# A change to a kernel

A Trainium2 kernel in Tile. Each change is traced through the code before it is run; then its result is given, and at the end why.

## The inputs

From the reference program:

~~~python
kernel_name = 'mk_perceiver_d1_seqx_r2_0d6eca'
~~~

The reference program's inputs, by name, type and shape:

~~~text
x: float32 [1, 256, 512]
ctx_1024: float32 [1, 25088, 512]
L0_xattn_Wq: float32 [512, 512]
L0_xattn_bq: float32 [512]
L0_xattn_Wk: float32 [512, 512]
L0_xattn_bk: float32 [512]
L0_xattn_Wv: float32 [512, 512]
L0_xattn_bv: float32 [512]
L0_attn_w_in: float32 [1536, 512]
L0_attn_kernel_offsets: float32 [16, 16]
L0_attn_kernel_amplitudes: float32 [16, 16]
L0_attn_kernel_sharpness: float32 [16, 16]
L0_ffn_Wg: float32 [512, 8]
L0_ffn_W1: float32 [8, 512, 1024]
L0_ffn_W2: float32 [8, 512, 1024]
L0_ffn_W3: float32 [8, 1024, 512]
~~~

## The kernel

This version passes the check below. Parts that the changes do not touch are left out, as marked.

~~~python
import math
from contextlib import ExitStack
import concourse.bass as bass
import concourse.tile as tile
from concourse import mybir
from concourse.masks import make_identity
F32 = mybir.dt.float32
FR = mybir.dt.float32r
F16 = mybir.dt.float16
BF16 = mybir.dt.bfloat16
U16 = mybir.dt.uint16
I32 = mybir.dt.int32
# ... lines 13 to 15 left out
PSUM = bass.MemoryType.PSUM
DRAM = bass.MemoryType.DRAM
D = 512
P = 128
SB = 896
# ... lines 21 to 26 stand in the diff
    mv = pool.tile([P, 2], F32, tag="ln_mv", name="ln_mv")
    if st is None:
        st = pool.tile([P, 6], F32, tag="ln_st", name="ln_st")
        nc.vector.bn_stats(st, x)
    nc.vector.bn_aggr(mv, st)
    rs = pool.tile([P, 1], F32, tag="ln_rs", name="ln_rs")
    nc.scalar.activation(rs, mv[:, 1:2], AF.Sqrt, bias=eps[:, 0:1])
    nc.vector.reciprocal(rs, rs)
    nc.vector.tensor_scalar(out, x, mv[:, 0:1], rs[:, 0:1], op0=ALU.subtract, op1=ALU.mult)
def xattn(nc, tc, a, xb, nsb, eps, idf, rd, ctp, nxt):
    KL, VL, CL, XL, ML = 4, 4, 12, 3, 2
    ctx16 = a["ctx_1024"][0].bitcast(U16).rearrange("(n two) d -> two n d", two=2)
    with ExitStack() as ctx:
        w = ctx.enter_context(tc.tile_pool(name="w", bufs=1))
        dram = ctx.enter_context(tc.tile_pool(name="qd", bufs=1, space=DRAM))
        sb = ctx.enter_context(tc.tile_pool(name="xa", bufs=2))
        ps = ctx.enter_context(tc.tile_pool(name="xa_ps", bufs=1, space=PSUM))
        qd = dram.tile([P, 8, 2, P], F32, name="qd")
        wk = w.tile([P, 2, 4, D], FR, name="wk")
        wv = w.tile([P, 2, 4, D], FR, name="wv")
        bk = w.tile([P, 4], F32, name="bk")
        bq = w.tile([P, 4], F32, name="bq")
        qs = w.tile([P, 8, 2, P], FR, name="qs")
        wraw = ctp.tile([P, 3, 4, D], F32, tag="ct", bufs=2, name="wraw")
# ... lines 51 to 54 left out
        def psum():
            return ps.tile([P, 512], F32, tag="kv", bufs=3, name="kv_ps")
        def small():
            return sb.tile([P, D], F32, tag="v", bufs=15, name="small")
        def transposed(name, emit):
            for dt in range(4):
                p = ps.tile([P, 512], F32, tag="kv", bufs=3, name="tp")
                for et in range(4):
                    nc.tensor.transpose(p[:, et * P:et * P + P],
                                        wraw[:, WI[name], et, dt * P:dt * P + P], idf)
                emit(dt, p)
        def split_to(dst):
            def emit(dt, p):
                nc.scalar.copy(dst[:, 0, dt, :], p)
# ... lines 69 to 77 left out
        def setup_q():
# ... lines 79 to 81 left out
            xh = [small() for _ in range(2)]
            for i in range(2):
                layernorm(nc, sb, xb[:, i, :], xh[i], eps)
            wq = [small() for _ in range(4)]
            transposed("L0_xattn_Wq", lambda dt, p: (nc.vector.tensor_copy if dt % 2 else nc.scalar.copy)(wq[dt], p))
            xt = [small() for _ in range(2)]
            for i in range(2):
                p = ps.tile([P, 512], F32, tag="kv", bufs=3, name="tp")
                for dt in range(4):
                    nc.tensor.transpose(p[:, dt * P:dt * P + P], xh[i][:, dt * P:dt * P + P], idf)
# ... lines 92 to 94 left out
            st = [[sb.tile([P, 2, 2, P], FR, tag="v", bufs=15, name="st") for _ in range(2)] for _ in range(2)]
            for et in range(4):
                p = ps.tile([P, 512], F32, tag="kv", bufs=3, name="q_ps")
                for dt in range(4):
                    nc.tensor.matmul(p[:, :256], lhsT=wq[dt][:, et * P:et * P + P],
                                     rhs=xt[dt // 2][:, 256 * (dt % 2):256 * (dt % 2) + 256],
                                     start=(dt == 0), stop=(dt == 3))
                qf = sb.tile([P, HALF], F32, tag="klo", bufs=2, name="qf")[:, :256]
                nc.vector.tensor_scalar(qf, p[:, :256], -0.125, bq[:, et:et + 1], op0=ALU.mult, op1=ALU.add)
                for i in range(2):
                    d = st[i][et // 2][:, et % 2]
                    f = qf[:, i * P:i * P + P]
                    nc.scalar.copy(d[:, 0, :], f)
# ... lines 108 to 119 left out
        NU = 16 * nsb
        units = [(u // (8 * nsb), (u // 8) % nsb, u % 8) for u in range(NU)]
        planes = {}
        xs = {}
        cts = {}
        tk = {}
        vt = {}
# ... lines 127 to 134 left out
        def ct_load(n):
            g, r = n // (2 * nsb), n % (2 * nsb)
            x = sb.tile([P, 8, HALF], U16, tag="x16", bufs=1, name="x16")
            nc.sync.dma_start_transpose(x, ctx16[g, r * HALF:r * HALF + HALF, :])
            xs[n] = x
        def ct_move(n):
            x = xs.pop(n)
            pl = sb.tile([P, 2, 4, HALF], U16, tag="pl16", bufs=2, name="pl16")
# ... lines 143 to 146 left out
        def ct_words(n, k):
            s, half = n // 2, n % 2
            if half == 0 and k == 0:
                cts[s] = ctp.tile([P, 2, 4, SB], FR, tag="ct", bufs=2, name="ct")
            pl = planes[n]
            c32 = sb.tile([P, HALF], F32, tag="c32", bufs=2, name="c32")
# ... lines 153 to 155 left out
            if k == 3:
                del planes[n]
            return cts[s][:, :, k, half * HALF:half * HALF + HALF], c32
        def ct_hi(c, c32):
            nc.scalar.copy(c[:, 0], c32)
        def ct_lo(c, c32):
            nc.vector.tensor_sub(c[:, 1], c32, c[:, 0].bitcast(F32))
        def k_mm(m, half):
            s, et = m // 4, m % 4
            if half == 0:
                tk[2 * m] = sb.tile([P, SB], FR, tag="tk", bufs=4, name="tk")
                tk[2 * m + 1] = sb.tile([P, SB], FR, tag="tk", bufs=4, name="tk")
            c = cts[s]
            h0 = half * HALF
            p = ps.tile([P, 512], F32, tag="kv", bufs=3, name="kps")[:, :HALF]
            n = 0
            for dt in range(4):
                for wi, ci in ((0, 0), (0, 1), (1, 0)):
                    nc.tensor.matmul(p, lhsT=wk[:, wi, dt, et * P:et * P + P],
                                     rhs=c[:, ci, dt, h0:h0 + HALF],
# ... lines 176 to 178 left out
        def k_out(m, half, p):
            et = m % 4
            h0 = half * HALF
            ta = tk[2 * m][:, h0:h0 + HALF]
            tb = tk[2 * m + 1][:, h0:h0 + HALF]
            hi = sb.tile([P, HALF], FR, tag="khi", bufs=2, name="khi")
            lo = sb.tile([P, HALF], FR, tag="klo", bufs=2, name="klo")
            nc.scalar.activation(hi, p, AF.Identity, bias=bk[:, et:et + 1])
            nc.vector.scalar_tensor_tensor(lo, p, bk[:, et:et + 1], hi.bitcast(F32),
                                           op0=ALU.add, op1=ALU.subtract)
# ... lines 189 to 191 left out
        def v_mm(gidx, k):
            s, g = gidx // 2, gidx % 2
            c = cts[s]
            p = ps.tile([P, 512], F32, tag="kv", bufs=3, name="vps")[:, :256]
# ... lines 196 to 203 left out
        def v_out(gidx, k, p):
            v = sb.tile([P, 4, 2, 64], FR, tag="v", bufs=15, name="v")
            vt[(gidx, k)] = v
            p = p.rearrange("p (h e) -> p h e", h=4)
            nc.scalar.copy(v[:, :, 0, :], p)
            nc.vector.tensor_sub(v[:, :, 1, :], p, v[:, :, 0, :].bitcast(F32))
# ... lines 210 to 216 stand in the diff
                                     rhs=t[:, half * HALF:half * HALF + HALF],
                                     start=(i == 0), stop=(i == 1))
            if (g, s) == (0, nsb - 1):
                nc.sync.dma_start(qs[:, j].bitcast(F32), qd[:, j])
            return p
        def s_max(u, p):
# ... lines 223 to 229 stand in the diff
                nc.vector.tensor_scalar(nm, mx, PSHIFT, negm[j][:, 0:1], op0=ALU.add, op1=ALU.min)
            old, negm[j] = negm.get(j), nm
            return old, nm
        def s_exp(u, p, old, nm):
            g, s, j = units[u]
            if s > 0:
                al = sb.tile([P, 1], F32, tag="al", bufs=6, name="al")
                nc.scalar.activation(al, old, AF.Exp, bias=nm[:, 0:1], scale=-1.0)
                alpha[u] = al
            pt = sb.tile([P, 2, HALF], F32, tag="p", bufs=1, name="p")
            rs = sb.tile([P, 1], F32, tag="rs", bufs=6, name="rs")
            nc.scalar.activation(pt, p, AF.Exp, bias=nm[:, 0:1], scale=-1.0, accum_out=rs)
# ... lines 242 to 252 left out
        def pt_cast(u, part):
            pq = Pt[u]
            if part == 0:
                PT[u] = sb.tile([P, NT, 2, P], FR, tag="pt", bufs=1, name="pt")
            k0, k1 = ((0, 4), (4, 7))[part]
            nc.scalar.copy(PT[u][:, k0:k1].rearrange("p t i q -> p i t q"), pq[:, :, k0:k1, :])
            if part == 1:
                del Pt[u]
        def av_mm(u):
# ... lines 262 to 270 stand in the diff
                    del vt[(gi, k)]
            return p
        def o_lo(p):
            o1 = sb.tile([P, P], F32, tag="o1", bufs=2, name="o1")
            nc.scalar.copy(o1, p[:, 128:256])
# ... lines 276 to 283 stand in the diff
            g, s, j = units[u]
            if (s, j) == (0, 0):
                accs[g] = sb.tile([P, 8, P], F32, tag="acc", bufs=1, name="acc")
                lsum[g] = sb.tile([P, 8], F32, tag="l", bufs=2, name="l")
            acc, l = accs[g], lsum[g]
            rs = rsum.pop(u)
            if s == 0:
                nc.vector.tensor_copy(acc[:, j, :], p)
                nc.gpsimd.tensor_copy(l[:, j:j + 1], rs)
            else:
                al = alpha.pop(u)
                nc.vector.scalar_tensor_tensor(acc[:, j, :], acc[:, j, :], al[:, 0:1], p,
# ... lines 296 to 316 stand in the diff
            if 0 <= u + 1 < NU:
                sp = s_mm(u + 1)
            if 0 <= u - 1 < NU:
                op = av_mm(u - 1)
            if 0 <= u + 1 < NU:
                om = s_max(u + 1, sp)
            if 0 <= u - 1 < NU:
                o1 = o_lo(op)
            if 0 <= u + 1 < NU:
                pt = s_exp(u + 1, sp, *om)
            if 0 <= u - 1 < NU:
                o_sum(op, o1)
            v = u + CL
            ct = v >= 0 and v // 4 < NH
            if ct:
                c = ct_words(v // 4, v % 4)
                ct_hi(*c)
            if 0 <= u + 1 < NU:
# ... lines 335 to 337 left out
                ct_load(n)
            if ct:
                ct_lo(*c)
            m = (u + KL) // 2
# ... lines 342 to 352 stand in the diff
            if v + ML >= 0 and (v + ML) % 4 == 0 and n < NH:
                ct_move(n)
            gidx, r = (u + VL) // 4, (u + VL) % 4
            if u + VL >= 0 and gidx < NU // 4:
                vs = [v_mm(gidx, 2 * r)]
                if vsplit[r] == 2:
                    v_out(*vs.pop())
                    vs.append(v_mm(gidx, 2 * r + 1))
# ... lines 361 to 387 stand in the diff
            if u == -2:
                setup_q()
                tisa_table(nc, a, lambda shape: sb.tile(shape, F32, tag="ti%d" % shape[-1],
                                                          bufs=3 if shape[-1] == 2 else 1, name="ti"),
                           small, psum, rd)
            slot(u)
        E = mybir.EngineType
# ... lines 395 to 400 stand in the diff
                   allow_small_or_imprecise_dtypes=True)
    off, shp, amp = (small([P, 2]) for _ in range(3))
    for src, dst in (("offsets", off), ("sharpness", shp), ("amplitudes", amp)):
        nc.gpsimd.dma_start(dst, a["L0_attn_kernel_" + src].rearrange("(t h) k -> (h k) t", t=2),
                            allow_slow_non_contiguous=True)
    own = small([P, 8])
    nc.vector.memset(own, 1.0)
    nc.gpsimd.affine_select(out=own, in_=own, pattern=[[-16, 8]], compare_op=ALU.is_ge,
                            fill=0.0, base=0, channel_multiplier=1)
    nc.gpsimd.affine_select(out=own, in_=own, pattern=[[16, 8]], compare_op=ALU.is_ge,
                            fill=0.0, base=15, channel_multiplier=-1)
    sel = small([P, 2, 16])
    nc.vector.memset(sel, 0.0)
    for t in range(2):
        nc.vector.tensor_scalar_mul(sel[:, t, 8 * t:8 * t + 8], own, amp[:, t:t + 1])
# ... lines 416 to 418 left out
    p = psum()[:16]
    for t in range(2):
        e = mid()
        nc.scalar.activation(e, rel, AF.Square, bias=off[:, t:t + 1])
        nc.scalar.activation(e, e, AF.Exp, scale=shp[:, t:t + 1])
        nc.tensor.matmul(p, lhsT=sel[:, t, :], rhs=e, start=(t == 0), stop=(t == 1))
    tab = mid()[:16]
# ... lines 426 to 455 stand in the diff
        self.xk[t], self.xq[t] = small(), small()
        p = psum()
        for dt in range(4):
            nc.tensor.matmul(p[:, dt * P:dt * P + P], lhsT=xh[:, dt * P:dt * P + P], rhs=self.rev,
                             start=True, stop=True)
        nc.vector.tensor_copy(self.xk[t], p)
        p = psum()
# ... lines 463 to 491 stand in the diff
            return ps.tile([P, 512], F32, tag=tag, bufs=bufs, name=tag)
        def small():
            return sb.tile([P, D], F32, tag="tmp", bufs=4, name="tmp")
        bias = {}
        def load_bias(i, g):
            b = bias[i, g] = sb.tile([P, 4, 2, P], F32, tag="bias", bufs=4, name="bias")
            for t in range(2):
                par, at = (1, 0) if i == t else (0, i)
                first = self.rd.offset + 4 * g * D + 256 * par + at
                nc.sync.dma_start(b[:, :, t, :], bass.AP(tensor=self.rd.tensor, offset=first,
                                                         ap=[[1, P], [D, 4], [1, P]]))
        for g in range(4):
            load_bias(0, g)
        rs = gate.sb.tile([P, 2, 16], F32, name="rs")
        scale = float(1.0 / 32.0 ** 0.5)
        def logits(i, hp):
            p = bank().rearrange("p (n j) -> p n j", n=2)
# ... lines 509 to 513 left out
        def soft(i, hp, p):
            lg = sb.tile([P, 2, 256], F32, tag="lg", bufs=4, name="lg_s")
            b = bias[i, hp // 2].rearrange("p h t q -> p h (t q)")[:, 2 * (hp % 2):2 * (hp % 2) + 2, :]
            nc.vector.scalar_tensor_tensor(lg, p, -scale, b, op0=ALU.mult, op1=ALU.subtract)
            mn = sb.tile([P, 2], F32, tag="mn", bufs=4, name="mn")
            nc.vector.tensor_reduce(mn, lg, axis=AX.X, op=ALU.min)
            for n, h in enumerate((2 * hp, 2 * hp + 1)):
                nc.scalar.activation(lg[:, n, :], lg[:, n, :], AF.Exp, bias=mn[:, n:n + 1], scale=-1.0,
                                     accum_out=rs[:, i, h:h + 1])
            return i, hp, lg
        def turn(i, hp, lg):
            pt = bank("pt", 2).rearrange("p (n t q) -> p n t q", n=2, t=2)
            for n in range(2):
                for t in range(2):
                    nc.tensor.transpose(pt[:, n, t, :], lg[:, n, t * P:t * P + P], self.idf)
            pts = sb.tile([P, 2, 2, P], F32, tag="pts", bufs=3, name="pts")
            nc.scalar.copy(pts, pt)
            return i, hp, pts
        def out(i, hp, pts):
            half = hp // 4
            if hp % 4 == 0:
                o[i, half] = bank("o", 2)
# ... lines 536 to 539 left out
        def fin(i, half, t):
            s = slice(256 * half, 256 * half + 256)
            t = t[:, :256].rearrange("p (h d) -> p h d", h=8)
            nc.vector.tensor_mul(t, o[i, half][:, :256].rearrange("p (h d) -> p h d", h=8),
                                 rs[:, i, 8 * half:8 * half + 8].rearrange("p (h u) -> p h u", u=1)
                                 .to_broadcast([P, 8, 32]))
            nc.vector.tensor_add(self.xb[:, i, s], self.xb[:, i, s], t.rearrange("p h d -> p (h d)"))
            gate.stats(i, half)
        o = {}
# ... lines 549 to 567 stand in the diff
                pa.append(soft(*new))
            if n >= 3:
                i, hp, _ = pb[0]
                out(*pb.pop(0))
                if hp % 4 == 3:
                    half = slice(2 * hp - 6, 2 * hp + 2)
                    nc.vector.reciprocal(rs[:, i, half], rs[:, i, half])
                    if (i, hp) != (1, 7):
                        fin(i, hp // 4, small())
                    if (i, hp) == (0, 7):
                        gate.norm(0)
                if i == 1 and hp == 1:
                    gate.logits(0, bank)
                if i == 1 and hp == 3:
                    gate.choose(0)
        self.warm(AF.Sqrt)
        return lambda t: fin(1, 1, t)
class Gate:
    def __init__(self, nc, a, xb, eps, idf, sb):
        self.nc, self.xb, self.eps, self.idf, self.sb = nc, xb, eps, idf, sb
        self.ones = sb.tile([P, P], BF16, name="ones")
        nc.vector.memset(self.ones, 1.0)
        self.before = sb.tile([P, P], BF16, name="before")
        nc.gpsimd.affine_select(out=self.before, in_=self.ones, pattern=[[1, P]], compare_op=ALU.is_gt,
                                fill=0.0, base=0, channel_multiplier=-1)
        self.slot = sb.tile([P, 256], F32, name="slot")
        nc.gpsimd.iota(self.slot, pattern=[[1, 256]], base=1, channel_multiplier=0,
                       allow_small_or_imprecise_dtypes=True)
        self.ex = sb.tile([P, 8], F32, name="ex")
        nc.gpsimd.iota(self.ex, pattern=[[1, 8]], base=0, channel_multiplier=0, allow_small_or_imprecise_dtypes=True)
        self.lower = sb.tile([P, 8, 8], F32, name="lower")
        nc.vector.memset(self.lower, 1.0)
        nc.gpsimd.affine_select(out=self.lower, in_=self.lower,
                                pattern=[[1, 8], [-1, 8]], compare_op=ALU.is_gt,
                                fill=0.0, base=0, channel_multiplier=0)
        self.wg = sb.tile([P, 4, 8], F32, name="wg")
        nc.sync.dma_start(self.wg, a["L0_ffn_Wg"].rearrange("(t p) e -> p t e", p=P))
        self.xh = sb.tile([P, 2, D], F32, name="xh")
        self.xr = sb.tile([P, 2, 2, D], FR, name="xr")
        self.st = {}
        self.lg = sb.tile([P, 2, 8], F32, name="lg")
        self.rank = sb.tile([P, 2, 8], F32, name="rank")
        self.sel = sb.tile([P, 2, 8], BF16, name="sel")
        self.pos = sb.tile([P, 2, 8], F32, name="pos")
        self.oh = [sb.tile([P, 12, P], FR, name=f"oh{i}") for i in range(2)]
    def stats(self, i, half):
        if half == 0:
            self.st[i] = self.sb.tile([P, 2, 6], F32, tag="ln_st2", bufs=2, name="ln_st2")
        self.nc.vector.bn_stats(self.st[i][:, half, :], self.xb[:, i, 256 * half:256 * half + 256])
    def norm(self, i):
        layernorm(self.nc, self.sb, self.xb[:, i, :], self.xh[:, i, :], self.eps, self.st[i])
    def logits(self, i, bank):
        nc = self.nc
        p = bank()
        for dt in range(4):
            nc.tensor.transpose(p[:, dt * P:dt * P + P], self.xh[:, i, dt * P:dt * P + P], self.idf)
        xt = self.sb.tile([P, D], F32, tag="xt", bufs=1, name="xt")
        nc.vector.tensor_copy(xt, p)
        nc.scalar.copy(self.xr[:, 0, i], self.xh[:, i, :])
        nc.gpsimd.tensor_sub(self.xr[:, 1, i], self.xh[:, i, :], self.xr[:, 0, i].bitcast(F32))
        p = bank()
# ... lines 629 to 632 left out
    def choose(self, i):
# ... lines 634 to 636 left out
        own = lg[:, i, :].rearrange("p (e o) -> p e o", o=1).to_broadcast([P, 8, 8])
        oth = lg[:, i, :].rearrange("p (o e) -> p o e", o=1).to_broadcast([P, 8, 8])
        nc.vector.tensor_tensor(gt, oth, own, op=ALU.is_gt)
        nc.vector.tensor_tensor(ge, oth, own, op=ALU.is_ge)
# ... lines 641 to 644 left out
    def number(self, bank):
        nc, sel, sb = self.nc, self.sel, self.sb
        cp = bank()
        nc.tensor.matmul(cp[:, 0:8], lhsT=self.before, rhs=sel[:, 0, :], start=True, stop=True)
        nc.tensor.matmul(cp[:, 8:16], lhsT=self.ones, rhs=sel[:, 0, :], start=True, stop=False)
        nc.tensor.matmul(cp[:, 8:16], lhsT=self.before, rhs=sel[:, 1, :], start=False, stop=True)
        nc.vector.scalar_tensor_tensor(self.pos, cp[:, 0:16].rearrange("p (i e) -> p i e", i=2), 1.0, sel,
                                       op0=ALU.add, op1=ALU.mult)
        cn = bank()
        nc.tensor.matmul(cn[:, 0:8], lhsT=self.ones, rhs=sel[:, 0, :], start=True, stop=False)
        nc.tensor.matmul(cn[:, 0:8], lhsT=self.ones, rhs=sel[:, 1, :], start=False, stop=True)
        for e in range(2):
            self.one_hots(e)
        self.over = sb.tile([P, 8], F32, name="over")
        nc.vector.tensor_single_scalar(self.over, cn[:, 0:8], P + 0.5, op=ALU.is_gt)
    def one_hots(self, t):
        for i in range(2):
            col, at = (self.pos[:, i, t:t + 1], 0) if t < 8 else (self.pos3[:, i, t - 8:t - 7], P)
            self.nc.vector.tensor_scalar(self.oh[i][:, t, :], self.slot[:, at:at + P], col, None, op0=ALU.is_equal)
    def weights(self):
        nc, sb = self.nc, self.sb
# ... lines 666 to 676 left out
    def combine(self):
        nc, s01, w2 = self.nc, self.s01, self.w2
        nc.vector.tensor_scalar_add(w2[:, 0], w2[:, 1], 1.0)
        nc.vector.reciprocal(w2[:, 0], w2[:, 0])
# ... lines 681 to 683 left out
        for i in range(2):
            nc.vector.tensor_scalar_mul(c1, s01[:, 0, i], w2[:, 0, i:i + 1])
            nc.vector.scalar_tensor_tensor(self.comb[:, i, 0:8], s01[:, 1, i], w2[:, 1, i:i + 1], c1,
                                           op0=ALU.mult, op1=ALU.add)
    def places(self):
        nc, sb, over, comb = self.nc, self.sb, self.over, self.comb
# ... lines 690 to 694 left out
        for k in range(3):
            nc.vector.scalar_tensor_tensor(mask[:, k, :], nth, float(k), over, op0=ALU.is_equal, op1=ALU.mult)
        num = sb.tile([P, 4], F32, name="num")
        t3 = sb.tile([P, 3, 8], F32, name="t3")
        nc.vector.tensor_mul(t3, mask, self.ex.rearrange("p (o e) -> p o e", o=1).to_broadcast([P, 3, 8]))
# ... lines 700 to 709 left out
def moe(nc, tc, xb, idf, gate, loaded, at, fin, ps0, done):
    with ExitStack() as ctx:
        sb = ctx.enter_context(tc.tile_pool(name="mo", bufs=1, reuse_waits="tile"))
# ... lines 713 to 716 left out
        fin(sb.tile([P, D], F32, tag="sl", bufs=2, name="tmp"))
        gate.norm(1)
        loaded.split(2, nc.gpsimd)
        gate.logits(1, bank0)
        at.warm(AF.Exp)
        loaded.split(3, nc.gpsimd)
        gate.choose(1)
        gate.number(bank0)
        gate.weights()
        at.warm(AF.Silu)
        done()
        ps = ctx.enter_context(tc.tile_pool(name="mo_ps", bufs=1, space=PSUM, reuse_waits="tile"))
        xr, oh = gate.xr, gate.oh
# ... lines 730 to 738 stand in the diff
                        nc.tensor.matmul(p, lhsT=xr[:, k, i, dt * P:dt * P + P], rhs=oh[i][:, 2 * g:2 * g + 2, :],
                                         start=(i + k == 0), stop=(i + k == 2))
                nc.scalar.copy(xg[g][:, 0, dt, :], p)
                nc.vector.tensor_sub(xg[g][:, 1, dt, :], p, xg[g][:, 0, dt, :].bitcast(F32))
        back = sb.tile([P, 12, 2, P], FR, name="back")
        def turn_back(g):
            p = bank("t", 2).rearrange("p (t i q) -> p t i q", t=2, i=2)
            for k in range(2):
                for i in range(2):
                    nc.tensor.transpose(p[:, k, i, :], oh[i][:, 2 * g + k, :].bitcast(F32), idf)
            nc.scalar.copy(back[:, 2 * g:2 * g + 2], p)
        def places():
            gate.places()
            loaded.numbers = gate.numbers
        def three(p, x, w, first, last):
            for n, (xi, wi) in enumerate(((0, 0), (0, 1), (1, 0))):
                nc.tensor.matmul(p, lhsT=x[xi], rhs=w[wi], start=(first and n == 0), stop=(last and n == 2))
        class Tile:
# ... lines 757 to 763 stand in the diff
                for dt in range(4):
                    three(p, [xg[g][:, k, dt, s:s + P] for k in range(2)], (wh[:, dt, :], wl[:, dt, :]),
                          dt == 0, dt == 3)
                if w == 0:
                    sl = sb.tile([P, D], F32, tag="sl", bufs=2, name="sl")
                    nc.scalar.activation(sl, p, AF.Silu)
# ... lines 770 to 775 stand in the diff
                    nc.tensor.transpose(p[:, k * P:k * P + P], self.u[hh][:, k * P:k * P + P], idf)
                ut = sb.tile([P, 2, D], FR, tag="ut", bufs=2, name="ut")
                nc.scalar.copy(ut[:, 0], p)
                nc.vector.tensor_sub(ut[:, 1], p, ut[:, 0].bitcast(F32))
                self.u[hh] = ut
            def second(self, hh):
                wh, wl = loaded.take(self.t, 2, hh)
                if hh == 0:
                    self.y = bank("y", 1)
                for k in range(4):
                    three(self.y, [self.u[hh][:, n, k * P:k * P + P] for n in range(2)], (wh[:, k, :], wl[:, k, :]),
                          hh + k == 0, hh + k == 4)
                if hh == 1:
                    yr = sb.tile([P, 2, D], FR, tag="yr", bufs=2, name="yr")
                    nc.scalar.copy(yr[:, 0], self.y)
                    nc.vector.tensor_sub(yr[:, 1], self.y, yr[:, 0].bitcast(F32))
                    self.y = yr
            def spread(self):
                for i in range(2):
                    p = bank(f"o{i}", 1)
                    for n in range(2):
                        nc.tensor.matmul(p, lhsT=back[:, self.t, i, :], rhs=self.y[:, n],
                                         start=(n == 0), stop=(n == 1))
                    nc.vector.scalar_tensor_tensor(xb[:, i, :], p, gate.comb[:, i, self.t:self.t + 1], xb[:, i, :],
                                                   op0=ALU.mult, op1=ALU.add)
        def tiles(ts, extra):
# ... lines 802 to 843 stand in the diff
        self.nc, self.a, self.pool = nc, a, pool
        self.order = []
        for ts in (range(9), range(9, 11)):
            for t in ts:
                self.order += [(t, 0, 0), (t, 1, 0)] + [(t - 1, 2, 1)] * (t != ts[0])
                self.order += [(t, 0, 1), (t, 1, 1), (t, 2, 0)]
            self.order.append((ts[-1], 2, 1))
        self.raw, self.parts, self.expert = {}, {}, {}
        self.nload = self.nsplit = 0
    def load(self, n):
        while self.nload < min(n, len(self.order)):
            t, w, hh = key = self.order[self.nload]
            if t < 8:
                e = slice(t, t + 1)
# ... lines 858 to 862 left out
            if w < 2:
                src = self.a["L0_ffn_W%d" % (w + 1)][e, :, hh * D:hh * D + D].rearrange("o (t p) h -> p (o t) h", p=P)
            else:
                src = self.a["L0_ffn_W3"][e, hh * D:hh * D + D, :].rearrange("o (t p) d -> p (o t) d", p=P)
            self.raw[key] = self.pool.tile([P, 4, D], F32, tag="raw", bufs=RAWS, name="raw")
            self.nc.sync.dma_start(self.raw[key], src)
            self.nload += 1
    def split(self, n, engine=None):
        while self.nsplit < min(n, len(self.order)):
            self.load(self.nsplit + 1)
            key = self.order[self.nsplit]
            raw = self.raw.pop(key)
            part = self.out.tile([P, 2, 4, D], FR, tag="part", bufs=PARTS, name="part")
            self.nc.scalar.copy(part[:, 0], raw)
            engine = engine or (self.nc.gpsimd if self.nsplit % 3 == 2 else self.nc.vector)
            engine.tensor_sub(part[:, 1], raw, part[:, 0].bitcast(F32))
            self.parts[key] = part[:, 0], part[:, 1]
            self.nsplit += 1
    def take(self, *key):
        n = self.order.index(key)
        end = 54 if n < 54 else len(self.order)
        self.load(min(n + PARTS + RAWS, end))
        self.split(min(n + PARTS, end))
        return self.parts.pop(key)
def body(nc, tc, a, out, nsb=14, upto=3):
    with ExitStack() as ctx:
        cp = ctx.enter_context(tc.tile_pool(name="const", bufs=1))
        dr = ctx.enter_context(tc.tile_pool(name="drt", bufs=1, space=DRAM))
        idf = cp.tile([P, P], F32, name="idf")
        make_identity(nc, idf)
        eps = cp.tile([P, 1], F32, name="eps")
        nc.vector.memset(eps, 1e-5)
        xb = cp.tile([P, 2, D], F32, name="xb")
        nc.sync.dma_start(xb, a["x"].rearrange("o (p two) d -> p (o two) d", two=2))
        rd = dr.tile([16, 2, 256], F32, name="rd")
        rev = cp.tile([P, P], F32, name="rev")
        nc.vector.memset(rev, 1.0)
        nc.gpsimd.affine_select(out=rev, in_=rev, pattern=[[1, P]], compare_op=ALU.is_equal,
                                fill=0.0, base=-(P - 1), channel_multiplier=1)
        own = cp.tile([P, 4], F32, name="own")
        nc.vector.memset(own, 1.0)
        nc.gpsimd.affine_select(out=own, in_=own, pattern=[[-32, 4]], compare_op=ALU.is_ge,
                                fill=0.0, base=0, channel_multiplier=1)
        nc.gpsimd.affine_select(out=own, in_=own, pattern=[[32, 4]], compare_op=ALU.is_ge,
                                fill=0.0, base=31, channel_multiplier=-1)
        E = mybir.EngineType
        junk = cp.tile([P, 1], F32, name="junk")
# ... lines 910 to 916 stand in the diff
            gp = c2.enter_context(tc.tile_pool(name="gate", bufs=1, reuse_waits="tile"))
            gate = Gate(nc, a, xb, eps, idf, gp)
            sb = c3.enter_context(tc.tile_pool(name="at", bufs=1, reuse_waits="tile"))
            c4 = ExitStack()
            ps = c4.enter_context(tc.tile_pool(name="at_ps", bufs=1, space=PSUM, reuse_waits="tile"))
            w.load(RAWS)
            with tc.manual_schedule(engines={E.PE, E.Activation, E.DVE, E.Pool}):
                fin = at.run(tc, sb, ps, gate)
                c3.close()
                moe(nc, tc, xb, idf, gate, w, at, fin, ps, c4.close)
        nc.sync.dma_start(out.rearrange("o (p two) d -> p (o two) d", two=2), xb)
# ... lines 928 to 945 left out
~~~

## The check

Each version is built for the chip and then run in the instruction-level simulator with its race detector on. The run must end, and the outputs must be finite and agree with the reference within bounds. A version can fail by a data race, a semaphore race, a deadlock, NaN or inf, wrong values, a read of memory that it has not written, or a refusal by the build. The simulator fills memory that was never written with NaN and refuses most reads of bytes that still belong to an earlier tile. Tile gives a tile its slot at its first write; tiles of one tag take their slots in the order in which the code first writes them, while other ready work may be reordered; a deadlock over slots is found when the kernel is built. The race detector takes semaphore waits and drains, with what follows from them, as order. Queue order serves between TensorE's matmuls and transposes, except in the row-tile case below; on another engine it does not order a compute instruction's write after an earlier compute instruction's read, whatever the distance. It also counts as data races, when nothing orders them, two engines on one PSUM bank and 32-partition quadrant, reads included; two matmuls from different row tiles of one tiling mode into one bank and quadrant; and two Pool instructions in which different Q7 cores both read or both write the same 16 partitions, the cores being counted from each operand's start partition. A wait on an engine's compute instruction covers its earlier compute instructions. Most reads of SBUF or PSUM bytes last written under another tensor's name are refused, padding included.

## Change 1, to the kernel above

~~~diff
--- before.py
+++ after.py
@@ -21,6 +21,7 @@
 HALF = 448
 NT = 7
 PSHIFT = 15 * math.log(2.0)
+FILL = 1, 1
 RAWS = 7
 PARTS = 4
 def layernorm(nc, pool, x, out, eps, st=None):
@@ -210,7 +211,7 @@
         def s_mm(u):
             g, s, j = units[u]
             t = tk.pop(u)
-            p = ps.tile([P, 2, 512], F32, tag="s", bufs=1, name="s_ps")[:, :, :HALF]
+            p = ps.tile([P, 2, 512], F32, tag="s", bufs=2, name="s_ps")[:, :, :HALF]
             for half in range(2):
                 for i in range(2):
                     nc.tensor.matmul(p[:, half, :], lhsT=qs[:, j, i, :],
@@ -223,7 +224,7 @@
             g, s, j = units[u]
             mx = sb.tile([P, 1], F32, tag="mx", bufs=3, name="mx")
             nc.vector.tensor_reduce(mx, p, axis=AX.XY, op=ALU.min)
-            nm = sb.tile([P, 1], F32, tag="nm", bufs=20, name="nm")
+            nm = sb.tile([P, 1], F32, tag="nm", bufs=10, name="nm")
             if s == 0:
                 nc.vector.tensor_scalar_add(nm, mx, PSHIFT)
             else:
@@ -262,9 +263,9 @@
             g, s, j = units[u]
             t = PT.pop(u)
             gi = u // 4
-            p = ps.tile([P, 512], F32, tag="o", bufs=1, name="av_ps")[:, :256]
+            p = ps.tile([P, 512], F32, tag="o", bufs=1, name="av_ps")
             for k in range(NT):
-                nc.tensor.matmul(p, lhsT=vt[(gi, k)][:, j % 4, :, :], rhs=t[:, k, :, :],
+                nc.tensor.matmul(p[:, :256], lhsT=vt[(gi, k)][:, j % 4, :, :], rhs=t[:, k, :, :],
                                  start=(k == 0), stop=(k == NT - 1))
             if j % 4 == 3:
                 for k in range(NT):
@@ -276,8 +277,8 @@
             return o1
         def o_sum(p, o1):
             nc.vector.tensor_add(o1, p[:, 0:128], o1)
-        def ot_mm(o1):
-            p = ps.tile([P, 512], F32, tag="ot", bufs=1, name="ot_ps")[:, :P]
+        def ot_mm(p, o1):
+            p = p[:, 384:512]
             nc.tensor.transpose(p, o1, idf)
             return p
         def acc_out(u, p):
@@ -296,21 +297,20 @@
                                                op0=ALU.mult, op1=ALU.add)
                 nc.gpsimd.tensor_scalar(l[:, j:j + 1], l[:, j:j + 1], al[:, 0:1], rs[:, 0:1],
                                         op0=ALU.mult, op1=ALU.add)
-            if s == nsb - 1 and j == 7:
-                rl = sb.tile([P, 8], F32, tag="rl", bufs=1, name="rl")
-                nc.vector.reciprocal(rl, l)
-                o = acc[:, :, 0:64]
-                nc.vector.tensor_add(o, o, acc[:, :, 64:128])
-                for h in range(8):
-                    xs = xb[:, g, h * 64:h * 64 + 64]
-                    nc.vector.scalar_tensor_tensor(xs, acc[:, h, 0:64], rl[:, h:h + 1], xs,
-                                                   op0=ALU.mult, op1=ALU.add)
+            if s == nsb - 1:
+                o = acc[:, j, 0:64]
+                x = xb[:, g, j * 64:j * 64 + 64]
+                nc.vector.tensor_add(o, o, acc[:, j, 64:128])
+                nc.vector.reciprocal(l[:, j:j + 1], l[:, j:j + 1])
+                nc.vector.scalar_tensor_tensor(x, o, l[:, j:j + 1], x, op0=ALU.mult, op1=ALU.add)
+                nxt.stats(g, j)
         NH = 4 * nsb
         vsplit = (2, 2, 2, 1)
         setup_k()
         vpend = None
         def slot(u):
             nonlocal vpend
+            prepare(u)
             if vpend is not None:
                 v_out(*vpend)
                 vpend = None
@@ -342,11 +342,13 @@
             k = u + KL >= 0 and m < NU // 2
             if k:
                 kp = k_mm(m, (u + KL) % 2)
+            fill(u, FILL[0])
             if 0 <= u - 1 < NU:
-                tp = ot_mm(o1)
+                tp = ot_mm(op, o1)
                 acc_out(u - 1, tp)
             if k:
                 k_out(*kp)
+            fill(u, FILL[1])
             if 0 <= u < NU:
                 pt_cast(u, 0)
             n = (v + ML) // 4
@@ -361,27 +363,24 @@
                 vpend = vs.pop()
             if 0 <= u < NU:
                 pt_cast(u, 1)
-            ahead(u)
-        def ahead(u):
+            if u == NU - 1:
+                nxt.warm(AF.Sqrt)
+        ahead = []
+        def prepare(u):
             at = nxt
             if u == NU - 12:
                 at.load_w(ctp)
             if u == NU - 10:
                 at.norm(0, sb, small())
-            if u == NU - 6:
-                at.turn(0, small, psum)
-            if u >= NU - 4 and u < NU - 1:
-                if u == NU - 4:
-                    at.wt = ctp.tile([P, 3, 4, D], F32, tag="ct", bufs=2, name="w_in_t")
-                at.turn_w((0, 1, 2)[u - NU + 4], psum)
-            if u == NU - 1:
+            if u == NU - 4:
                 at.take(ctp)
-                at.keys(0, psum)
-                at.values(0, psum)
-            if u == NU:
-                at.queries(0, psum)
-            if u == NU - 2:
-                at.warm(AF.Sqrt)
+                ahead.extend(at.turn_w(0, psum) + [lambda: at.turn(0, small, psum)] + at.keys(0, psum) +
+                             at.turn_w(1, psum) + at.values(0, psum) + at.turn_w(2, psum) + at.queries(0, psum))
+        def fill(u, n):
+            if u >= NU - 4:
+                for f in ahead[:n]:
+                    f()
+                del ahead[:n]
         for u in range(-CL - XL, -1):
             if u == -VL - 1:
                 setup_v()
@@ -395,6 +394,7 @@
         with tc.manual_schedule(engines={E.PE, E.Activation, E.DVE}):
             for u in range(-1, NU + 2):
                 slot(u)
+            fill(NU, len(ahead))
 def tisa_table(nc, a, small, mid, psum, rd):
     rel = mid()
     nc.gpsimd.iota(rel, pattern=[[1, D]], base=-255, channel_multiplier=0,
@@ -426,30 +426,42 @@
     nc.vector.tensor_copy(tab.rearrange("h (w m) -> h m w", w=2), p.rearrange("h (m w) -> h m w", w=2))
     nc.gpsimd.dma_start(rd.rearrange("h w m -> h (w m)"), tab)
 class Attn:
-    def __init__(self, nc, a, xb, eps, idf, rev, own, junk, rd):
+    def __init__(self, nc, a, xb, eps, idf, rev, own, junk, rd, stp):
         self.nc, self.a, self.xb, self.eps, self.idf, self.rev, self.own, self.rd = nc, a, xb, eps, idf, rev, own, rd
         self.xh, self.xq, self.xk = {}, {}, {}
         self.junk = junk
+        self.st = {}
+        self.stp = stp
     def load_w(self, pool):
         self.raw = pool.tile([P, 3, 4, D], F32, tag="ct", bufs=2, name="w_in")
         for c in range(3):
             self.nc.sync.dma_start(self.raw[:, c],
                                    self.a["L0_attn_w_in"][c * D:c * D + D].rearrange("(t p) d -> p t d", p=P))
     def turn_w(self, c, psum):
-        for dt in range(4):
-            p = psum()
-            for et in range(4):
-                self.nc.tensor.transpose(p[:, et * P:et * P + P], self.raw[:, c, et, dt * P:dt * P + P], self.idf)
-            (self.nc.vector.tensor_copy if dt % 2 else self.nc.scalar.copy)(self.wt[:, c, dt, :], p)
+        def piece(k):
+            def f():
+                for dt in (2 * k, 2 * k + 1):
+                    p = psum()
+                    for et in range(4):
+                        self.nc.tensor.transpose(p[:, et * P:et * P + P], self.raw[:, c, et, dt * P:dt * P + P],
+                                                 self.idf)
+                    (self.nc.vector.tensor_copy if dt % 2 else self.nc.scalar.copy)(self.wt[:, c, dt, :], p)
+            return f
+        return [piece(k) for k in range(2)]
     def take(self, pool):
+        self.wt = pool.tile([P, 3, 4, D], F32, tag="ct", bufs=2, name="w_in_t")
         kqv = pool.tile([P, 12, D], F32, tag="ct", bufs=2, name="kqv")
         self.k = kqv[:, 0:2].rearrange("p a (c q) -> p (a c) q", q=256)
         self.v = kqv[:, 2:4]
         self.q = kqv[:, 4:12].rearrange("p (t r) d -> p t r d", t=2)
     def warm(self, function):
         self.nc.scalar.activation(self.junk, self.eps, function)
+    def stats(self, t, j):
+        if j == 0:
+            self.st[t] = self.stp.tile([P, 8, 6], F32, tag="st8", bufs=2, name="st8")
+        self.nc.vector.bn_stats(self.st[t][:, j, :], self.xb[:, t, 64 * j:64 * j + 64])
     def norm(self, t, pool, xh):
-        layernorm(self.nc, pool, self.xb[:, t, :], xh, self.eps)
+        layernorm(self.nc, pool, self.xb[:, t, :], xh, self.eps, self.st[t])
         self.xh[t] = xh
     def turn(self, t, small, psum):
         nc, xh = self.nc, self.xh[t]
@@ -463,29 +475,45 @@
         for dt in range(4):
             nc.tensor.transpose(p[:, dt * P:dt * P + P], xh[:, dt * P:dt * P + P], self.idf)
         nc.scalar.copy(self.xq[t], p)
-    def project(self, w, x, psum):
-        p = psum()
-        for c in range(4):
-            for dt in range(4):
-                self.nc.tensor.matmul(p[:, c * P:c * P + P], lhsT=self.wt[:, w, dt, c * P:c * P + P],
-                                      rhs=x[:, dt * P:dt * P + P], start=(dt == 0), stop=(dt == 3))
-        return p.rearrange("p (c q) -> p c q", c=4)
+    def project(self, w, x, psum, done):
+        bank = []
+        def piece(c):
+            def f():
+                if c % 2 == 0:
+                    bank.append(psum())
+                p = bank[-1]
+                for dt in range(4):
+                    self.nc.tensor.matmul(p[:, c % 2 * P:c % 2 * P + P], lhsT=self.wt[:, w, dt, c * P:c * P + P],
+                                          rhs=x()[:, dt * P:dt * P + P], start=(dt == 0), stop=(dt == 3))
+                if c % 2:
+                    done(slice(c - 1, c + 1), p[:, :256].rearrange("p (c q) -> p c q", c=2))
+            return f
+        return [piece(c) for c in range(4)]
     def keys(self, t, psum):
-        self.nc.scalar.copy(self.k[:, :, t * P:t * P + P], self.project(0, self.xk[t], psum))
+        def done(c, p):
+            self.nc.scalar.copy(self.k[:, c, t * P:t * P + P], p)
+        return self.project(0, lambda: self.xk[t], psum, done)
     def queries(self, t, psum):
-        p = self.project(2, self.xq[t], psum)
-        for r in range(4):
-            out = self.q[:, t, r].rearrange("p (c q) -> p c q", c=4)
-            if r % 2:
-                self.nc.vector.tensor_scalar_mul(out, p, self.own[:, r:r + 1])
-            else:
-                self.nc.scalar.activation(out, p, AF.Copy, scale=self.own[:, r:r + 1])
+        def done(c, p):
+            for r in range(4):
+                out = self.q[:, t, r].rearrange("p (c q) -> p c q", c=4)[:, c, :]
+                if r % 2:
+                    self.nc.vector.tensor_scalar_mul(out, p, self.own[:, r:r + 1])
+                else:
+                    self.nc.scalar.activation(out, p, AF.Copy, scale=self.own[:, r:r + 1])
+        return self.project(2, lambda: self.xq[t], psum, done)
     def values(self, t, psum):
-        p = psum()
-        for dt in range(4):
-            self.nc.tensor.matmul(p, lhsT=self.xk[t][:, dt * P:dt * P + P], rhs=self.wt[:, 1, dt, :],
-                                  start=(dt == 0), stop=(dt == 3))
-        self.nc.vector.tensor_copy(self.v[:, t, :], p)
+        bank = []
+        def piece(dt):
+            def f():
+                if dt == 0:
+                    bank.append(psum())
+                self.nc.tensor.matmul(bank[0], lhsT=self.xk[t][:, dt * P:dt * P + P], rhs=self.wt[:, 1, dt, :],
+                                      start=(dt == 0), stop=(dt == 3))
+                if dt == 3:
+                    self.nc.vector.tensor_copy(self.v[:, t, :], bank[0])
+            return f
+        return [piece(dt) for dt in range(4)]
     def run(self, tc, sb, ps, gate):
         nc, k, q, v = self.nc, self.k, self.q, self.v
         def bank(tag="x", bufs=4):
@@ -549,19 +577,21 @@
         self.norm(1, sb, small())
         self.warm(AF.Exp)
         self.turn(1, small, bank)
-        self.keys(1, bank)
+        todo = self.keys(1, bank)
         pa, pb = [], []
         order = [(i, hp) for i in range(2) for hp in range(8)]
+        for f in todo:
+            f()
+        todo = self.values(1, bank) + self.queries(1, bank)
         for n in range(len(order) + 3):
             if n < len(order):
                 i, hp = order[n]
                 new = logits(i, hp)
                 if hp % 2 == 1 and i == 0:
                     load_bias(1, hp // 2)
-            if n == 1:
-                self.values(1, bank)
-            if n == 4:
-                self.queries(1, bank)
+            for f in todo[:2]:
+                f()
+            del todo[:2]
             if n >= 2 and pa:
                 pb.append(turn(*pa.pop(0)))
             if n < len(order):
@@ -730,9 +760,10 @@
         def bank(tag, bufs):
             return ps.tile([P, 512], F32, tag=tag, bufs=bufs, name=tag)
         xg = {}
-        def gather(g):
-            xg[g] = sb.tile([P, 2, 4, 2 * P], FR, tag="xg", bufs=2, name="xg")
-            for dt in range(4):
+        def gather(g, dts=range(4)):
+            for dt in dts:
+                if dt == 0:
+                    xg[g] = sb.tile([P, 2, 4, 2 * P], FR, tag="xg", bufs=2, name="xg")
                 p = bank("h", 3)[:, :2 * P]
                 for i in range(2):
                     for k in range(2):
@@ -757,7 +788,7 @@
             def __init__(self, t):
                 self.t = t
                 self.u = [None, None]
-            def hidden(self, hh, w):
+            def hidden(self, hh, w, then=None):
                 g, s = self.t // 2, self.t % 2 * P
                 wh, wl = loaded.take(self.t, w, hh)
                 p = bank("h", 3)
@@ -770,6 +801,8 @@
                     self.u[hh] = sl
                 else:
                     nc.vector.tensor_mul(self.u[hh], p, self.u[hh])
+                if then:
+                    then()
             def turn(self, hh):
                 p = bank("t", 2)
                 for k in range(4):
@@ -802,42 +835,46 @@
             old = None
             for t in ts + [None]:
                 new = None if t is None else Tile(t)
+                ex = extra.get(t, [None] * 4)
                 if new:
-                    new.hidden(0, 0)
+                    new.hidden(0, 0, ex[0])
                 if old:
                     old.turn(1)
                 if new:
-                    new.hidden(0, 1)
-                if t in extra:
-                    extra[t]()
+                    new.hidden(0, 1, ex[1])
                 if old:
                     old.second(1)
                 if new:
-                    new.hidden(1, 0)
+                    new.hidden(1, 0, ex[2])
                     new.turn(0)
-                    new.hidden(1, 1)
+                    new.hidden(1, 1, ex[3])
                 if old:
                     old.spread()
                 if new:
                     new.second(0)
                 old = new
+        def one_hots(g):
+            for t in (2 * g, 2 * g + 1):
+                if t < 11:
+                    gate.one_hots(t)
+                else:
+                    for i in range(2):
+                        nc.vector.tensor_copy(oh[i][:, t, :], oh[i][:, t - 1, :].bitcast(F32))
         def pair(g):
-            def f():
-                for t in (2 * g, 2 * g + 1):
-                    if t < 11:
-                        gate.one_hots(t)
-                    else:
-                        for i in range(2):
-                            nc.vector.tensor_copy(oh[i][:, t, :], oh[i][:, t - 1, :].bitcast(F32))
-                gather(g)
-                turn_back(g)
-            return f
+            return [lambda dt=dt: gather(g, [dt]) for dt in range(3)] + [lambda: (gather(g, [3]), turn_back(g))]
+        extra = {2 * g - 1: pair(g) for g in range(1, 5)}
+        extra[0] = [None, lambda: turn_back(0), None, lambda: one_hots(1)]
+        extra[2] = [None, None, places, lambda: one_hots(2)]
+        extra[4] = [None, None, None, lambda: one_hots(3)]
+        extra[6] = [None, None, None, lambda: one_hots(4)]
         gather(0)
         gate.combine()
-        tiles(list(range(9)), {0: lambda: turn_back(0), 1: pair(1), 2: places, 3: pair(2), 5: pair(3), 7: pair(4)})
+        tiles(list(range(9)), extra)
         n = nc.values_load(gate.numbers[0:1, 3:4], min_val=0, max_val=3)
         with tc.If(n > 1):
-            pair(5)()
+            one_hots(5)
+            for f in pair(5):
+                f()
             tiles([9, 10], {})
 class Weights:
     def __init__(self, nc, a, pool):
@@ -910,7 +947,7 @@
         with ExitStack() as c2:
             c3 = ExitStack()
             ctp = c3.enter_context(tc.tile_pool(name="ctp", bufs=1, side="right"))
-            at = Attn(nc, a, xb, eps, idf, rev, own, junk, rd)
+            at = Attn(nc, a, xb, eps, idf, rev, own, junk, rd, cp)
             xattn(nc, tc, a, xb, nsb, eps, idf, rd, ctp, at)
             wpool = c2.enter_context(tc.tile_pool(name="moew", bufs=1, reuse_waits="tile"))
             w = Weights(nc, a, wpool)
~~~

### Trace

**1. Hunks in order.**
- `FILL = 1, 1`: one deferred piece at each of two points per slot.
- `s_mm`: PSUM tag "s" (2 banks a tile) goes from bufs 1 to 2.
- `s_max`: tag "nm" goes from bufs 20 to 10.
- `av_mm`: returns the whole "o" bank and writes `[:, :256]`.
- `ot_mm`: transposes into columns 384:512 of that "o" tile. Tag "ot" is gone.
- `acc_out`: the finish is done per head, with a new call `nxt.stats(g, j)`.
- `slot`: `prepare(u)` first, two `fill` calls, and `warm` moved to NU-1.
- `prepare`/`fill`: the Attn setup becomes a list. `wt` and `kqv` (tag "ct") are both created at NU-4. A final `fill` drains the list.
- `Attn`: `turn_w`, `project`, `keys`, `queries` and `values` are split into pieces. New "st8" tile `[P, 8, 6]` in `cp`, which `norm` reads.
- `run`: values(1) and queries(1) are emitted two pieces per n.
- `moe`: `gather` per dt, `then` hooks, `one_hots` separated.

**2. PSUM space in `xa_ps`.** "kv" 3 banks, "s" now 4, "o" 1, total 8. `pq = Pt[u]`, with shape `p i t q` over 7×128 columns, comes from lines 242 to 252, which are left out. If it had its own two-bank tag, the old total was 3+2+1+1+2 = 9, more than 8. The passing code therefore has no such tag, and `pq` sits in SBUF, in one bank, or on tag "s". A one-bank tag would give 9 now. A second allocation of tag "s" would carry its own `bufs=` argument, which the diff does not touch. The deciding lines are left out, so this stays open.

**3. "nm" with 10 slots.** `negm[j]` from unit u is read as `old` at unit u+8, by `s_max` and by the `al` activation in `s_exp`. A slot is free for tile u+10, written in slot u+9, once tile u is released. Its last reader, `s_exp(u+8)`, is emitted in slot u+7, earlier in every engine's order. At g=1, s=0 (units 112 to 119) `old` goes unread, which only frees slots sooner. Nine tiles live against ten slots: no cycle.

**4. Shared "o" bank.** In slot u, `av_mm(u-1)` writes 0:256, `o_lo` reads 128:256 on ScalarE, `o_sum` reads 0:128 on VectorE, then the transpose writes 384:512. The transpose reads `o1`, written by `nc.vector.tensor_add(o1, p[:, 0:128], o1)`, which itself follows the ScalarE copy. Both PSUM reads therefore end before the transpose starts. The Trainium skill, "PSUM — Partial Sum Buffer", states that `first_mm` clears bits and not data. The accumulation group ended at k=6 in any case. The next `av_mm` takes a new tile with bufs=1 and waits for `acc_out`'s VectorE read, emitted one slot earlier. Closed.

**5. Per-head finish.** NU = 224. For g=0, s=13 the units are 104 to 111; for g=1 they are 216 to 223, with `acc_out` in slots 217 to 224. `l[:, j]` is updated by GpSimd, then inverted in place once per j at the last s; nothing accumulates into it afterwards. The arithmetic per head equals the removed block.

**6. "st8" writers.** `self.st[0]` gets all eight `[:, j, :]` written by slot 112, and `norm(0)` reads it at u=212. `self.st[1]` is complete at slot 224, and `norm(1)` runs in `run`, afterwards. Each `bn_stats` follows the update of its own 64 columns of `xb`. The groups are of equal size, and `Gate.stats` feeds `bn_aggr` a 3-D `[P, 2, 6]` tile. Eight groups give 48 values; the Trainium skill does not say whether `bn_aggr` limits this. The new SBUF use is 2×192 bytes, partly offset by ten fewer "nm" slots.

**7. The `ahead` list.** It holds 2+1+4+2+4+2+4 = 19 pieces.
- Slot 220: `turn_w(0)` twice.
- Slot 221: `turn(0)`, keys c0.
- Slot 222: keys c1, c2.
- Slot 223: keys c3, `turn_w(1)` piece 0.
- Slot 224: `turn_w(1)` piece 1, values dt0.
- Slot 225: values dt1, dt2.
- Final fill: values dt3, `turn_w(2)`, queries.

Each `wt[:, c]` is written before its projection reads it. `xk[0]` is fetched through a lambda, after `turn`.

**8. Tag "ct", two slots: can `kqv` get one?** The context tiles are `cts[0..27]` (NH = 56). `cts[27]` is first written at v//4 = 54, u = 204. `raw` ("w_in") is loaded at u=212 and takes the slot of `cts[26]`, whose last `k_mm` (m=107) is at u=211 and whose last `v_mm` (gidx 53) is at u+4 = 215, also u=211.

`wt` is first written in slot 220 and takes the slot of `cts[27]`. Its last readers are m=111 and gidx 55 at u=219, so the slot is free. From slot 220 the two slots hold `raw` and `wt`.

**9. First write of `kqv`.** Piece keys c1, in slot 222 at the first fill, has `c % 2` true and calls `done`: `self.nc.scalar.copy(self.k[:, c, t * P:t * P + P], p)`. `self.k` is a view of `kqv`, so this write needs a third "ct" slot.
- `wt` stays live through queries(1) in `run`.
- `raw` is still read by `turn_w(1)` in slots 223 and 224 and by `turn_w(2)` in the final fill.

In the old order all three `turn_w` calls ran at NU-4 to NU-2, before `keys(0)` at NU-1, so `raw` was finished by then.

**10. Is there a cycle?** These slots lie inside `tc.manual_schedule(engines={E.PE, E.Activation, E.DVE})`, which fixes emission order on those engines. The ScalarE key copy K waits for the release of `raw`, which needs every `turn_w(2)` transpose on TensorE.

Slot 223 has `av_mm(222)` on TensorE. It reads `PT[222]`, written by `pt_cast(222, ·)` on ScalarE, and those copies come after K in slot 222. The `turn_w(1)` and `turn_w(2)` transposes are queued behind `av_mm(222)`. The chain is: K waits on the transposes, which wait on `av_mm(222)`, which waits on `pt_cast`, which waits on K.

The cycle holds even without that queue order on TensorE. The eight remaining `psum()` tiles rotate through three "kv" slots, and the even-dt ones are emptied by `nc.scalar.copy`, behind K.

**11. Free reordering on ScalarE, as a test.** Tiles of one tag are first written in code order. K holds the keys bank 0 unread. Keys bank 1 is written at c2 and read only by the second key copy, also blocked. That leaves one "kv" slot to rotate for `turn_w(1)`. The values bank then takes it and is read only by `tensor_copy(self.v[:, t, :], bank[0])`, a write into `kqv`. `turn_w(2)` finds no "kv" slot, so `raw` is never released. The cycle does not depend on the schedule.

**12. Remaining hunks.**
- `run`: the values pieces go at n=0,1 and queries(1) at n=2,3. That is before `out` first reads `v` at n=3 and before logits with i=1 at n=8.
- `moe`: for g = 1 to 4, `one_hots(g)` runs at tile 2g-2, the gathers at tile 2g-1, and the first use of `xg[g]` is at tile 2g. `places` (t=2) precedes `one_hots(4)` (t=6), which needs `pos3`. `xg[g]` reuses the slot of `xg[g-2]`, last read at tile 2g-3.
- No fault shows here.

**13. Weighing.** The slot cycle on "ct" (steps 9 to 11) follows from printed lines on every schedule, and the build finds such a cycle. The open PSUM count and tag question of step 2 and the `bn_aggr` shape of step 6 could bring an earlier refusal, but neither is shown. The forecast is a deadlock reported at build time.

Verdict before the run: it deadlocks (chance of passing: 4 in 100).

### Result

The version deadlocked.

~~~text
DeadlockException: Deadlock detected!
Tile kqv_21033 (needed by I-21194, InstTensorCopy from kernel.py::494) is waiting for a slot of tag 'ct' of pool 'ctp' (bufs=2); all of that tag's slots are held by w_in_20320, w_in_t_21032.
If the tiles on a line above must be live at the same time, raise bufs= for their tag or give some of them another tag.
  line 979, in kernel: with tile.TileContext(nc) as tc:
~~~

## Trying a fix

Steps 9 and 10 found it: I-21194, the `self.k` copy, is the first write of kqv_21033; w_in_20320 still awaits later `turn_w` pieces, and w_in_t_21032 stays live. The repair must put all six `turn_w` pieces before `keys`; reordering `ahead` suffices.

~~~diff
--- before.py
+++ after.py
@@ -375,6 +375,7 @@
             if u == NU - 4:
                 at.take(ctp)
-                ahead.extend(at.turn_w(0, psum) + [lambda: at.turn(0, small, psum)] + at.keys(0, psum) +
-                             at.turn_w(1, psum) + at.values(0, psum) + at.turn_w(2, psum) + at.queries(0, psum))
+                ahead.extend(at.turn_w(0, psum) + at.turn_w(1, psum) + at.turn_w(2, psum) +
+                             [lambda: at.turn(0, small, psum)] + at.keys(0, psum) +
+                             at.values(0, psum) + at.queries(0, psum))
         def fill(u, n):
             if u >= NU - 4:
~~~

The last read of `raw` now falls in slot 222 and the first write of `kqv` in slot 224, so two "ct" slots serve. `turn` moves to slot 223, where seven `v` tiles, `xh` and its two outputs make 10 of 15. The pieces and space totals stay as they are. The "s" tag, the eight-group `bn_aggr` and the later stages could still hide a fault, so a pass is likely but not certain. Chance of passing: 80 in 100.

The patched version passed the check.

The run confirms that the new order of `ahead` removes the cycle and that no second fault shows in the simulator; the patched version was not run on a chip. The patch cures the fault for the check, since `raw` is finished before the first `kqv` write. It gives up only the interleaving of the `turn_w` pieces with `turn(0)`, `keys(0)` and `values(0)`. The "must" of the try is too strong: in this order it is enough that the `turn_w` pieces come before the second piece of `keys(0)`, whose copy is the first write of `kqv`; the first piece writes only a PSUM bank. No hunk was tested alone.

## Why change 1 failed

The rule, from the check's description, is that a tile takes its slot at its first write. A tile of a full tag can therefore be first written only if some holder's last use does not depend on that write. In the original kernel all three `turn_w` calls ran at NU-4 to NU-2, before `keys(0)` at NU-1, so `w_in` was released first.

On a chip. The build stops while the instructions are being ordered, so no program exists and nothing reaches a chip.

The trace in hindsight. Steps 8 and 9 decided it. They name the two holders and the blocked copy.

Step 6 puts `norm(0)` at u=212, which is false: it runs at NU-10 = 214, still after `self.st[0]` is complete. One count in step 10 covers only the `turn_w` tiles: "The eight remaining `psum()` tiles". Twelve follow the blocked copy: one keys bank, eight `turn_w`, one values, two queries. The cycle stands.

Step 10 assumed that `manual_schedule` fixes emission order; step 11 reached the cycle without that assumption. Step 2 rested on left-out lines, as did the writer of `pos3` in step 12.

The patched version keeps "s" at `bufs=2` and the `[P, 8, 6]` "st8" tile, so the doubts of steps 2 and 6 close for the build and the simulator.

To carry over. When setup work is split into pieces and reordered, list for each shared tag which tiles are live at every tile's first write, and compare the count with `bufs`. If the tag is full, look for at least one holder whose last use does not depend on the blocked write, whether directly, through an engine's order or through the slots of another tag.
